# A change to a kernel

A Trainium2 kernel in raw Bass. Each change is traced through the code before it is run; then its result is given, and at the end why.

## The inputs

From the reference program:

~~~python
kernel_name = 'mk_adaln_d1_jaxref_r8_616be5'
~~~

The reference program's inputs, by name, type and shape:

~~~text
L0_attn_x: float32 [8, 512, 128]
L0_attn_Wq: float32 [128, 128]
L0_attn_Wk: float32 [128, 128]
L0_attn_Wv: float32 [128, 128]
L0_attn_Wo: float32 [128, 128]
L0_ffn_Wqkv: float32 [6, 128, 3072]
L0_ffn_q_scale: float32 [6, 64]
L0_ffn_k_scale: float32 [6, 64]
L0_ffn_Wo: float32 [6, 1024, 128]
L0_ffn_ln_g: float32 [6, 128]
L0_ffn_ln_b: float32 [6, 128]
L0_ffn_W1: float32 [6, 128, 682]
L0_ffn_b1: float32 [6, 682]
L0_ffn_W2: float32 [6, 341, 128]
L0_ffn_b2: float32 [6, 128]
L0_c: float32 [8, 128]
L0_wmod: float32 [128, 768]
~~~

## The kernel

This version passes the check below. Parts that the changes do not touch are left out, as marked.

~~~python
import concourse.bass as bass
from concourse import mybir
from contextlib import ExitStack
import numpy as np
BATCH, TOKENS, DIM = 8, 512, 128
P = 128
TILES = TOKENS // P
A_HEADS = 16
A_HDIM = DIM // A_HEADS
DEPTH, HEADS, HDIM, WINDOW = 6, 16, 64, 32
INNER = HEADS * HDIM
FF = int(DIM * 4 * 2 / 3)
PAIRS = HEADS // 2
# ... lines 14 to 20 left out
def constants():
# ... lines 22 to 30 left out
    for g in range(4):
        for hh in range(4):
            for e in range(4):
                for d in range(A_HDIM):
                    src, dst = A_HDIM * (4 * g + hh) + d, 32 * hh + A_HDIM * e + d
# ... lines 36 to 39 left out
    half = np.arange(0, HDIM, 2, dtype=f)
# ... lines 41 to 46 left out
    rope = np.zeros((2, TOKENS, 2, HDIM), f)
# ... lines 48 to 58 left out
class Tally:
# ... lines 60 to 62 left out
        self.last = [e for e in self.steady if e.endswith("'")]
    def at(self, n, name):
        if isinstance(n, int) and n == 0:
            return self.first.index(name) + 1
        if isinstance(n, int) and n == NSEQ:
            return len(self.first) + (NSEQ - 1) * len(self.steady) + self.last.index(name) + 1
        return (n - 1) * len(self.steady) + len(self.first) + self.steady.index(name) + 1
# ... lines 70 to 73 left out
class AttnTally:
# ... lines 75 to 86 left out
    def at(self, b, name):
        return self.start(b) + self.events(b).index(name) + 1
# ... lines 89 to 111 left out
FILLS = fill_order()
BY_VECTOR = ("wo0'", "wo1'", "mean'", "var'", "spread'", "up3'", "up4'", "up5'")
FILL = Tally(FILLS)
# ... lines 115 to 118 left out
def program(nc, t_in, out):
    f32, f32r, bf16 = mybir.dt.float32, mybir.dt.float32r, mybir.dt.bfloat16
    ALU, ACT, AX = mybir.AluOpType, mybir.ActivationFunctionType, mybir.AxisListType
    def need(eng, sem, value):
        if not isinstance(value, int) or value > 0:
            eng.wait_ge(sem, value)
    ctx = ExitStack()
    with ctx:
# ... lines 127 to 130 left out
        sb, _, _ = alloc(ctx)
        resT = sb("resT", [P, BATCH, TOKENS])
        ident = sb("ident", [P, P])
# ... lines 134 to 143 left out
NEWTON = 3
RSQRT_STEPS = 1 + 3 * NEWTON
def rsqrt(nc, dve, x, y, t, sem, base):
    first_guess(nc, x, y, sem)
    for i in range(NEWTON):
        newton(nc, dve, x, y, t, sem, base, i)
    dve.wait_ge(sem, base + RSQRT_STEPS)
def first_guess(nc, x, y, sem):
    i32, ALU = mybir.dt.int32, mybir.AluOpType
    nc.vector.tensor_scalar(y.bitcast(i32), x.bitcast(i32), -0.5, float(0x5F3759DF), ALU.mult, ALU.add).then_inc(sem, 1)
def newton(nc, dve, x, y, t, sem, base, i):
    ALU = mybir.AluOpType
    dve.wait_ge(sem, base + 3 * i + 1)
    nc.vector.tensor_tensor(t, y, y, ALU.mult).then_inc(sem, 1)
    dve.wait_ge(sem, base + 3 * i + 2)
    nc.vector.scalar_tensor_tensor(t, t, -0.5, x, ALU.mult, ALU.mult).then_inc(sem, 1)
    dve.wait_ge(sem, base + 3 * i + 3)
    nc.vector.scalar_tensor_tensor(y, t, 1.5, y, ALU.add, ALU.mult).then_inc(sem, 1)
def part_a(nc, t_in, alloc, need, x_attended, resT, ident, masks, causal_mask, ident_bf, mod, vecs):
# ... lines 163 to 165 left out
    with ctx:
        sb, ps, sem = alloc(ctx)
# ... lines 168 to 176 left out
        rope = sb("rope", [P, 4, TOKENS])
# ... lines 178 to 247 left out
        def _(sp):
# ... lines 249 to 251 left out
            sp.dma_start(ident[:, :], t_in["ident"]).then_inc(loaded, 16)
# ... lines 253 to 258 left out
            sp.dma_start(rope[:, :, :], t_in["a_rope"]).then_inc(loaded, 16)
            sp.dma_start(sel_raw[:, :, :], t_in["a_sel"].rearrange("p g s f -> p (g s) f")).then_inc(loaded, 16)
            sp.dma_start(xtok[:, :, :], xv).then_inc(x_in, 16)
            with nc.sync.Fori(1, BATCH) as b:
                sp.wait_ge(g_dve, A_DVE.at(b, "yt'"))
                tiles = bass.ds((b - 1) * TILES, TILES)
                sp.dma_start(x_attended[:, tiles, :], xtok[:, tiles, :]).then_inc(kept, 16)
            sp.wait_ge(g_dve, A_DVE.at(BATCH, "yt'"))
            tiles = slice((BATCH - 1) * TILES, BATCH * TILES)
            sp.dma_start(x_attended[:, tiles, :], xtok[:, tiles, :]).then_inc(kept, 16)
# ... lines 269 to 273 left out
        def _(pe):
# ... lines 275 to 277 left out
            nc.tensor.transpose(sc[1][:, 0:BATCH], c_row[:, :], ident[0:BATCH, 0:BATCH]).then_inc(tr_w, 1)
# ... lines 279 to 297 left out
            def body(b, cur, prev, nxt):
                def fill(name, body):
# ... lines 300 to 322 left out
                def scores(i):
                    h, j = units[i]
                    g, hh = divmod(h, 4)
                    if j == 0 and hh == 0:
                        pe.wait_ge(g_act, A_ACT.at(b, "g7") if g == 3 else A_ACT.start(b))
# ... lines 328 to 330 left out
                    bank, width = sc[i % 3], (j + 1) * P
# ... lines 332 to 402 left out
        def _(act):
# ... lines 404 to 411 left out
            def body(b, cur, prev, nxt):
                def out(name, *args, **kw):
                    act.wait_ge(g_fill, A_FILL.at(b, name))
# ... lines 415 to 468 left out
        def _(pool):
            nc.gpsimd.memset(values[:, :, :, :], 0.0).then_inc(val_z, 1)
            with nc.gpsimd.Fori(0, BATCH) as b:
                for u in range(NQ):
# ... lines 473 to 475 left out
                    nc.gpsimd.tensor_tensor(pr, pr, rden[:, u % 2, :].rearrange("p (h o) -> p h o", o=1)
                                            .broadcast_to([P, 4, w]), ALU.mult).then_inc(scaled, 1)
        @block.vector
        def _(dve):
            nc.vector.memset(vecs[:, :, :], 0.0).then_inc(vec_z, 1)
            dve.wait_ge(ev_w, 1)
            for i in range(2):
                src = wT[:, i, :].rearrange("p (a two) -> p a two", two=2)
                dst = wT[:, 4 + i, :].rearrange("p (a two) -> p a two", two=2)
                nc.vector.tensor_scalar(dst[:, :, 0:1], src[:, :, 1:2], -1.0, None, ALU.mult).then_inc(rot_w, 1)
                nc.vector.tensor_copy(dst[:, :, 1:2], src[:, :, 0:1]).then_inc(rot_w, 1)
# ... lines 487 to 495 left out
            nc.vector.tensor_scalar(both, both, 1.0, None, ALU.add).then_inc(mod_d, 1)
            nc.vector.tensor_scalar(sgn[:, :, :], gates, 0.0, 2.0, ALU.is_ge, ALU.mult).then_inc(mod_d, 1)
            dve.wait_ge(mod_d, 2)
            nc.vector.tensor_scalar(sgn[:, :, :], sgn[:, :, :], -1.0, None, ALU.add).then_inc(mod_d, 1)
            dve.wait_ge(mod_d, 3)
            nc.vector.tensor_tensor(gates, gates, sgn[:, :, :], ALU.mult).then_inc(mod_d, 1)
            dve.wait_ge(mod_d, 4)
            nc.vector.scalar_tensor_tensor(gates, gates, 0.25, sgn[:, :, :], ALU.max, ALU.mult).then_inc(mod_d, 1)
            dve.wait_ge(mod_d, 5)
            dve.wait_ge(x_in, 16)
            def body(b, cur, prev, nxt):
                def norm(seq, ahead, part):
                    base = norms_before(b, ahead) * 9
                    root = norms_before(b, ahead) * RSQRT_STEPS
# ... lines 510 to 512 left out
                    if part == 1:
# ... lines 514 to 518 left out
                        nc.vector.tensor_scalar(var[:, :].rearrange("p (t o) -> p t o", o=1), mv[:, :, 1:2], 1e-5, None,
                                                ALU.add).then_inc(st, 1)
# ... lines 521 to 524 left out
                    if part == 2 + NEWTON:
                        dve.wait_ge(rstd_d, root + RSQRT_STEPS)
                        for j in range(TILES):
                            nc.vector.tensor_scalar(xn[:, j:j + 1, :], xtok[:, bass.ds(seq * TILES + j, 1), :], mv[:, j, 0:1],
                                                    rstd[:, j:j + 1], ALU.subtract, ALU.mult).then_inc(nrm, 1)
# ... lines 530 to 535 left out
                for i in range(NU + LAG + 1):
# ... lines 537 to 539 left out
                    if prev and i == 10:
                        dve.wait_ge(g_fill, A_FILL.at(b, "yt'"))
                        xb = xtok[:, bass.ds((b - 1) * TILES, TILES), :]
                        nc.vector.tensor_tensor(xb, gbank("yt'")[:, :].rearrange("p (t f) -> p t f", t=TILES), xb,
                                                ALU.add).then_inc(g_dve, 1)
# ... lines 545 to 548 left out
                    if nxt and i == 19:
                        if prev:
                            dve.wait_ge(g_fill, A_FILL.at(b, "h2'"))
# ... lines 552 to 555 left out
                    if nxt and 28 <= i < 32:
                        name, (c, r) = ("q", "qr", "k", "kr")[i - 28], divmod(i - 28, 2)
                        dve.wait_ge(g_fill, A_FILL.at(b, name))
                        nc.vector.tensor_tensor((rot1, rot2)[r][:, c, :], gbank(name)[:, :], rope[:, i - 28, :],
                                                ALU.mult).then_inc(g_dve, 1)
                        if r:
                            dve.wait_ge(*gfree(b, name))
                            nc.vector.tensor_tensor(rot1[:, c, :], rot1[:, c, :], rot2[:, c, :], ALU.add).then_inc(rope_a, 1)
# ... lines 564 to 582 left out
def part_b(nc, t_in, alloc, need, resT, ident, win_mask, ident_bf, vecs):
# ... lines 584 to 586 left out
    with ctx:
        sb, ps, sem = alloc(ctx)
# ... lines 589 to 595 left out
        rope0 = sb("rope0", [P, 2, TILES, 2, HDIM])
        rope = sb("rope_b", [P, 2, TILES, 2, HDIM])
        qks = sb("qks", [P, 2, HDIM])
        mean_w = sb("mean_w", [P, P])
        xa_hi = sb("xa_hi", [P, WINDOW + TOKENS], f32r)
# ... lines 601 to 610 stand in the diff
        prob = [sb(f"prob_b{i}", [P, PAIRS, 2, KEYS]) for i in range(2)]
        rmax = sb("rmax", [P, 2, PAIRS])
        rsum = sb("rsum", [P, PAIRS, 2])
        rinv = sb("rinv", [P, PAIRS, 2])
        pT = sb("pT", [P, PAIRS, P])
        vown = sb("vown", [P, 2, 2, PAIRS, HDIM])
        vmoved = sb("vmoved", [P, 3, PAIRS, HDIM])
        otok = sb("otok_b", [P, PAIRS, 2, HDIM])
        oT = sb("oT_b", [P, PAIRS, TOKENS])
        first_raw = oT[:, :, :].rearrange("p q t -> p (q t)")
        x1 = sb("x1", [P, TOKENS])
# ... lines 622 to 625 left out
        dev = hid[:, 1, :].rearrange("p (t f) -> p t f", t=TILES)
        proj = [ps(f"proj{c}", [P, INNER]) for c in range(2)]
# ... lines 628 to 631 left out
        zeroed = sem("zeroed")
        w_hi_done = sem("w_hi_done"); w_lo_done = sem("w_lo_done")
        x_hi_done = sem("x_hi_done"); x_lo_done = sem("x_lo_done")
        moved = sem("moved"); add_done = sem("add_done")
        pe_passed = sem("pe_passed"); sp_passed = sem("sp_passed")
# ... lines 637 to 643 stand in the diff
        prob_done = sem("prob_done")
        xs_done = sem("xs_done"); xq_done = sem("xq_done")
        h_done = sem("h_done")
        vec_done = sem("vec_done"); res_done = sem("res_done")
        block = ctx.enter_context(nc.Block())
        wqkv = t_in["L0_ffn_Wqkv"]
        half_tokens = TOKENS // 2
        stage = [[(slice(0, 64), WINDOW, 0, half_tokens), (slice(64, P), WINDOW + 1, 0, half_tokens - 1)],
                 [(slice(0, 64), WINDOW + half_tokens, half_tokens, half_tokens),
                  (slice(64, P), WINDOW + half_tokens, half_tokens - 1, half_tokens)]]
# ... lines 654 to 658 left out
        def free_before(n, name):
            kind = FILL.first if isinstance(n, int) and n == 0 else \
                FILL.last if isinstance(n, int) and n == NSEQ else FILL.steady
            i = kind.index(name)
            for k in range(i - 1, -1, -1):
                if bank_of(kind[k]) == bank_of(name):
                    e = kind[k]
                    return (dve_free, DVE_FREE.at(n, e)) if e in BY_VECTOR else (act_free, ACT_FREE.at(n, e))
            if kind is FILL.first:
# ... lines 668 to 670 left out
        def _(sp):
            sp.dma_start(rope0[:, :, :, :, :], t_in["b_rope"]).then_inc(consts_in, 16)
            def load_qks(layer):
                for c, name in enumerate(("L0_ffn_q_scale", "L0_ffn_k_scale")):
                    sp.dma_start(qks[:, c, :], t_in[name][layer, :].broadcast_to([P, HDIM])).then_inc(qks_in, 16)
            load_qks(bass.ds(0, 1))
            def load_wo(layer):
                src = t_in["L0_ffn_Wo"][layer, :, :]
                sp.dma_start(wo[:, 0, :, :], src.rearrange("l (c p) f -> p (l c) f", p=P)).then_inc(wo_in, 16)
                for s in range(2):
                    sp.dma_start(wo[64 * s:64 * s + 64, 1, :, :],
                                 src.rearrange("l (c s p) f -> s p (l c) f", s=2, p=64)[1 - s, :, :, :]).then_inc(wo_in, 16)
# ... lines 683 to 687 left out
            for s in range(BATCH):
                chunk = slice(s * WCHUNK, (s + 1) * WCHUNK)
                sp.dma_start(first_raw[:, chunk], wqkv[0, :, chunk]).then_inc(raw_in, 16)
            load_wo(bass.ds(0, 1))
            load_ffn(bass.ds(0, 1))
            def body(n, cur, prev):
                for j in range(TILES):
                    if cur and j == 0:
# ... lines 696 to 702 stand in the diff
                        if j == 1:
                            sp.wait_ge(fill, FILL.at(n, "wo1'"))
                            load_wo(layer)
                        if j == 3:
                            sp.wait_ge(fill, FILL.at(n, "down'"))
                            load_ffn(layer)
                    if cur:
                        sp.wait_ge(act_free, ACT_FREE.at(n, f"V{j}1"))
                        sp.sem_inc(sp_passed, 1)
                        if j or prev:
                            sp.wait_ge(fill, FILL.at(n, f"O{(j - 1) % TILES}1" + ("" if j else "'")))
                        own, before = vown[:, j % 2, :, :, :], vown[:, 1 - j % 2, :, :, :]
                        for dst, k, rows, src, b in ((64, 0, 64, own[0:64], 1), (0, 0, 64, own[64:P], 1),
# ... lines 716 to 718 left out
                            sp.dma_start(vmoved[dst:dst + rows, k, :, :], src[:, b, :, :]).then_inc(moved, 16)
            pipelined(sp, nc.sync, body)
        @block.tensor
        def _(pe):
            pe.wait_ge(zeroed, 6)
            def body(n, cur, prev):
                m = n - 1
                parity = (n // BATCH) % 2
                def begin(name):
                    need(pe, *free_before(n, name))
                    return ring[bank_of(name)]
                def split_product(bank, x_cols, w_cols):
                    nc.tensor.matmul(bank, xa_hi[:, x_cols], w_cols(w_hi), start=True, stop=False)
                    nc.tensor.matmul(bank, xa_hi[:, x_cols], w_cols(w_lo), start=False, stop=False)
                    return nc.tensor.matmul(bank, xa_lo[:, x_cols], w_cols(w_hi), start=False, stop=True)
                def project(j, q, c):
                    if j == 0 and c == 0:
                        pe.wait_ge(x_lo_done, 2 + q * 4)
                        pe.wait_ge(w_lo_done, BATCH + q)
                    if j == 2 and c == 0:
# ... lines 739 to 745 stand in the diff
                            return w[:, bass.ds(par, 1), off:off + 512]
                        last = split_product(proj[c][:, k * 512:(k + 1) * 512], xcols, cols)
                    last.then_inc(proj_full, 1)
                def values(t, b):
                    start = WINDOW + t * P
                    bank = begin(f"V{t}{b}")
                    def cols(w):
                        return w[:, bass.ds(parity, 1), 2 * INNER:3 * INNER].rearrange(
                            "p o (q h d) -> p (o q) h d", h=2, d=HDIM)[:, :, b, :]
                    split_product(bank[:, :], slice(start, start + P), cols).then_inc(fill, 1)
                def transpose_probs(t, mark):
                    pe.wait_ge(prob_done, (m if mark else n) * 4 + t + 1)
                    for i in range(2):
                        bank = begin(f"P{t}{i}{mark}")
                        for p in range(4):
                            last = nc.tensor.transpose(bank[:, p * P:(p + 1) * P], prob[t % 2][:, 4 * i + p, :, :].rearrange("p s k -> p (s k)"), ident[:, :])
                        last.then_inc(fill, 1)
                def weigh(t, mark):
                    pe.wait_ge(act_free, ACT_FREE.at(n, f"P{t}1{mark}"))
                    pe.wait_ge(moved, ((m if mark else n) * 4 + t + 1) * 7 * 16)
                    for s in range(2):
                        bank = begin(f"O{t}{s}{mark}")[:, :].rearrange("p (q k) -> p q k", q=PAIRS)
                        pe.sem_inc(pe_passed, 1)
                        for p in range(PAIRS):
                            for w in range(4):
# ... lines 771 to 773 left out
                                last = nc.tensor.matmul(
                                    bank[32 * w:32 * w + 32, p, :], pT[64 * s:64 * s + 64, p, 32 * w:32 * w + 32],
                                    v[64 * s:64 * s + 64, :], start=True, stop=True)
                        last.then_inc(fill, 1)
                def turn(t, mark):
                    pe.wait_ge(act_free, ACT_FREE.at(n, f"O{t}1{mark}"))
                    for i in range(2):
                        bank = begin(f"Q{t}{i}{mark}")
                        for p in range(4):
                            last = nc.tensor.transpose(bank[:, p * P:(p + 1) * P],
                                                       otok[:, 4 * i + p, :, :].rearrange("p s d -> p (s d)"), ident[:, :])
                        last.then_inc(fill, 1)
                def feed_down():
                    pe.wait_ge(w2_in, n * 32)
                    pe.wait_ge(dve_free, DVE_FREE.at(n, "up5'"))
                    bank = begin("down'")
                    for i, (o, w) in enumerate(FFC):
                        last = nc.tensor.matmul(bank[:, :], w2[0:w, i, :], hid[0:w, i, :], start=(i == 0), stop=(i == 2))
                    last.then_inc(fill, 1)
# ... lines 793 to 803 stand in the diff
                    if k == 0:
                        need(pe, sub_done, n * 4 + j)
                        for s in range(2):
                            mask = win_mask[j].rearrange("p (o k) -> p o k", o=1).broadcast_to([P, PAIRS, KEYS])
                            nc.tensor.matmul(scr[:, s, :, :], ident_bf, mask, start=True, stop=True)
                    else:
                        pe.sem_inc(pe_passed, 1)
                    for p in range(4 * k, 4 * k + 4):
                        for b in range(2):
                            for w in range(4):
                                s = b ^ (w // 2)
                                rows = slice(64 * b, 64 * b + 64)
# ... lines 816 to 824 left out
                def output(i):
                    pe.wait_ge(wo_in, n * 48)
                    pe.wait_ge(act_free, ACT_FREE.at(n, "Q31'"))
                    bank = begin(f"wo{i}'")
                    for p in range(PAIRS):
                        ot = oT[:, p, :].rearrange("p (t i k) -> p t i k", t=TILES, i=2)[:, :, i, :]
                        last = nc.tensor.matmul(bank[:, 0:TOKENS // 2], wo[:, i, p, :], ot, start=(p == 0),
                                                stop=(p == PAIRS - 1))
                    last.then_inc(fill, 1)
                def feed_up(pieces):
                    pe.wait_ge(w1_in, n * 16)
                    pe.wait_ge(h_done, m + 1)
                    for i in pieces:
                        o, w = FFC[i % 3]
                        o += FF if i < 3 else 0
                        bank = begin(f"up{i}'")
                        nc.tensor.matmul(bank[0:w, :], w1[:, o:o + w], xc[:, :], start=True, stop=True).then_inc(fill, 1)
                for j in range(TILES):
                    t, mark = (j - 1) % TILES, "'" if j == 0 else ""
                    on = prev if j == 0 else cur
                    ahead = (j + 1, n) if j < TILES - 1 else (0, n + 1)
                    if prev and j == 3:
                        feed_up((0, 1))
                    if cur:
                        project(*ahead, 0)
# ... lines 850 to 853 left out
                    if cur:
                        transpose_qk(j, 0)
                        if j == 1:
                            project(*ahead, 1)
                            transpose_qk(j, 1)
                        else:
                            transpose_qk(j, 1)
                            project(*ahead, 1)
# ... lines 862 to 870 left out
                    if prev and j == 2:
                        pe.wait_ge(xq_done, m + 1)
                        bank = begin("var'")
                        for i in range(TILES):
                            last = nc.tensor.matmul(bank[:, i:i + 1], xq[:, i * P:(i + 1) * P], mean_w[:, 0:1],
                                                    start=True, stop=True)
                        last.then_inc(fill, 1)
# ... lines 878 to 885 left out
                    if prev and j == 1:
                        pe.wait_ge(xs_done, n * 2)
                        bank = begin("mean'")
                        nc.tensor.matmul(bank[:, :], mean_w[:, :], xs[:, :], start=True, stop=True).then_inc(fill, 1)
                    if prev and j == 2:
                        pe.wait_ge(spread_done, m + 1)
                        bank = begin("spread'")
                        for i in range(TILES):
                            last = nc.tensor.transpose(bank[:, i * P:(i + 1) * P], dev[:, i, :], ident[:, :])
                        last.then_inc(fill, 1)
# ... lines 896 to 905 left out
        def _(act):
            act.wait_ge(zeroed, 6)
            def stage_hi(seq, half):
                for rows, col, tok, width in stage[half]:
# ... lines 910 to 915 left out
            for s in range(BATCH):
                chunk = slice(s * WCHUNK, (s + 1) * WCHUNK)
                split_hi(slice(0, 1), chunk, BATCH * 16, first_raw[:, chunk].rearrange("p (o f) -> p o f", o=1))
            stage_hi(slice(0, 1), 0)
            def body(n, cur, prev):
                m = n - 1
                def empty(name, dst, src=None):
                    act.wait_ge(fill, FILL.at(n, name))
                    nc.scalar.activation(dst, ring[bank_of(name)][:, :] if src is None else src, ACT.Copy).then_inc(act_free, 1)
                def squares_of(j, q, c):
                    act.wait_ge(proj_full, q * 8 + 2 * j + c + 1)
                    need(act, ss_done, q * 8 + 2 * j + c)
                    nc.scalar.activation(squares[:, :], proj[c][:, :], ACT.Square).then_inc(sq_done, 1)
# ... lines 929 to 931 left out
                for j in range(TILES):
                    t, mark = (j - 1) % TILES, "'" if j == 0 else ""
                    on = prev if j == 0 else cur
                    ahead = (j + 1, n) if j < TILES - 1 else (0, n + 1)
                    def qk_out(k):
                        for c, dst in enumerate((qT[:, 4 * k:4 * k + 4, :],
                                                 kT[:, 4 * k:4 * k + 4, WINDOW + j * P:WINDOW + (j + 1) * P])):
                            name = f"T{j}{2 * k + c}"
                            empty(name, dst, ring[bank_of(name)][:, :].rearrange("p (q k) -> p q k", q=4))
                    def values_out(b):
                        name = f"V{j}{b}"
                        if b == 0:
                            need(act, moved, (n * 4 + j) * 7 * 16)
                        empty(name, vown[:, j % 2, b, :, :],
                              ring[bank_of(name)][:, :].rearrange("p (q d) -> p q d", q=PAIRS))
                    if prev and j == 3:
                        for i in range(3):
                            w = FFC[i][1]
                            act.wait_ge(fill, FILL.at(n, f"up{i}'"))
                            nc.scalar.activation(hid[0:w, i, :], ring[bank_of(f"up{i}'")][0:w, :], ACT.Gelu,
                                                 bias=vec[0:w, 6 + i:7 + i]).then_inc(act_free, 1)
                    if cur:
                        squares_of(*ahead, 0)
                        qk_out(0)
                        squares_of(*ahead, 1)
                    if cur:
                        qk_out(1)
                    if prev and j == 1:
                        act.wait_ge(dve_free, DVE_FREE.at(n, "wo1'"))
# ... lines 961 to 981 left out
                    if prev and j == 2:
                        act.wait_ge(vec_done, n)
                        act.wait_ge(dve_free, DVE_FREE.at(n, "spread'"))
# ... lines 985 to 991 left out
                    if prev and j == 1:
                        act.wait_ge(dve_free, DVE_FREE.at(n, "mean'"))
# ... lines 994 to 1001 left out
                    if prev and j == 3:
                        act.wait_ge(fill, FILL.at(n, "down'"))
# ... lines 1004 to 1007 left out
        def _(pool):
# ... lines 1009 to 1015 left out
            def split_lo(parity, off, count, src=None):
                pool.wait_ge(w_hi_done, count)
                nc.gpsimd.tensor_tensor(w_lo[:, parity, off], w_raw[:, :].rearrange("p (o f) -> p o f", o=1) if src is None else src,
                                        w_hi[:, parity, off].bitcast(f32), ALU.subtract).then_inc(w_lo_done, 1)
            def load_vec(layer):
                nc.gpsimd.tensor_copy(vec[:, :].rearrange("p (v o) -> p v o", o=1), vecs[:, :, layer]).then_inc(vec_done, 1)
            for s in range(BATCH):
                chunk = slice(s * WCHUNK, (s + 1) * WCHUNK)
# ... lines 1024 to 1061 stand in the diff
                            pr, pr, rinv[:, :, :].rearrange("p q (s o) -> p q s o", o=1).broadcast_to([P, PAIRS, 2, KEYS]),
                            ALU.mult).then_inc(prob_done, 1)
                        if j == 1:
                            split_lo(bass.ds((n // BATCH + 1) % 2, 1), bass.ds((n % BATCH) * WCHUNK, WCHUNK), n + 1 + BATCH)
                if prev:
                    seq = bass.ds((n - 1) % BATCH, 1)
                    pool.wait_ge(act_free, ACT_FREE.at(n, "down'"))
                    nc.gpsimd.tensor_tensor(resT[:, seq, :], xc[:, :].rearrange("p (o t) -> p o t", o=1),
                                            x1[:, :].rearrange("p (o t) -> p o t", o=1), ALU.add).then_inc(res_done, 1)
# ... lines 1071 to 1074 left out
        def _(dve):
            dve.wait_ge(zeroed, 6)
            dve.wait_ge(consts_in, 16)
            def stage_lo(seq, half, count):
                for i, (rows, col, tok, width) in enumerate(stage[half]):
                    dve.wait_ge(x_hi_done, count + i + 1)
                    nc.vector.tensor_tensor(xa_lo[rows, col:col + width], resT[rows, seq, tok:tok + width],
                                            xa_hi[rows, col:col + width].bitcast(f32), ALU.subtract).then_inc(x_lo_done, 1)
# ... lines 1083 to 1134 stand in the diff
                        return ap.rearrange("p o (t i k) -> p (o t) i k", t=TILES, i=2)[:, :, i, :]
                    nc.vector.tensor_tensor(part(r3(x1[:, :])),
# ... lines 1137 to 1148 stand in the diff
                    if prev and j == 1 and not cur:
                        dve.wait_ge(res_done, n - 1)
# ... lines 1151 to 1159 stand in the diff
                        stage_lo(bass.ds(n % BATCH, 1), 1, 2 + n * 4)
                    if cur and j == 2:
# ... lines 1162 to 1170 stand in the diff
                        dve.wait_ge(max_done, n * 4 + j + 1)
                        nc.vector.tensor_tensor(
# ... lines 1173 to 1178 stand in the diff
                    if prev and j == 2:
                        dve.wait_ge(fill, FILL.at(n, "spread'"))
                        nc.vector.tensor_tensor(xc[:, :], xc[:, :], ring[bank_of("spread'")][:, :], ALU.mult).then_inc(dve_free, 1)
                    if prev and j == 3:
                        for i in range(3):
                            w = FFC[i][1]
                            name = f"up{3 + i}'"
                            dve.wait_ge(act_free, ACT_FREE.at(n, f"up{i}'"))
                            dve.wait_ge(fill, FILL.at(n, name))
# ... lines 1188 to 1208 stand in the diff
    ALU, ACT = mybir.AluOpType, mybir.ActivationFunctionType
    ctx = ExitStack()
    with ctx:
        sb, ps, sem = alloc(ctx)
        yt = [ps(f"yt{i}", [P, TOKENS]) for i in range(2)]
# ... lines 1214 to 1222 left out
        def _(pe):
            for b in range(BATCH):
                pe.wait_ge(scaled, b + 1)
                need(pe, added, b - 1)
                for j in range(TILES):
                    last = nc.tensor.transpose(yt[b % 2][:, j * P:(j + 1) * P], resT[:, b, j * P:(j + 1) * P], ident[:, :])
                last.then_inc(turned, 1)
        @block.vector
        def _(dve):
            for b in range(BATCH):
# ... lines 1233 to 1235 left out
                nc.vector.tensor_tensor(xb, yt[b % 2][:, :].rearrange("p (t f) -> p t f", t=TILES), xb, ALU.add).then_inc(added, 1)
        @block.sync
        def _(sp):
            for b in range(BATCH):
                tiles = slice(b * TILES, (b + 1) * TILES)
                sp.dma_start(xtok[:, tiles, :], x_attended[:, tiles, :]).then_inc(x_back, 16)
# ... lines 1242 to 1264 left out
~~~

## The check

Each version is built for the chip and then run in the instruction-level simulator with its race detector on. The run must end, and the outputs must be finite and agree with the reference within bounds. A version can fail by a data race, a semaphore race, a deadlock, NaN or inf, wrong values, a read of memory that it has not written, or a refusal by the build. The simulator fills memory that was never written with NaN and refuses most reads of bytes that still belong to an earlier tile. The race detector takes semaphore waits and drains, with what follows from them, as order. Queue order serves between TensorE's matmuls and transposes, except in the row-tile case below; on another engine it does not order a compute instruction's write after an earlier compute instruction's read, whatever the distance. It also counts as data races, when nothing orders them, two engines on one PSUM bank and 32-partition quadrant, reads included; two matmuls from different row tiles of one tiling mode into one bank and quadrant; and two Pool instructions in which different Q7 cores both read or both write the same 16 partitions, the cores being counted from each operand's start partition. A wait on an engine's compute instruction covers its earlier compute instructions. Most reads of SBUF or PSUM bytes last written under another tensor's name are refused, padding included.

## Change 1, to the kernel above

~~~diff
--- before.py
+++ after.py
@@ -601,10 +601,9 @@
         xa_lo = sb("xa_lo", [P, WINDOW + TOKENS], f32r)
         squares = sb("squares", [P, INNER])
         sums = sb("sums", [P, 2 * HEADS + TILES])
-        rnorm = sb("rnorm", [P, 2 * HEADS + TILES])
+        rnorm = sb("rnorm", [P, 2, 2 * HEADS + TILES])
         rtmp = sb("rtmp", [P, 2 * HEADS + TILES])
-        qkn = sb("qkn", [P, 2, INNER])
-        rc = sb("rc", [P, 2, INNER])
+        rc = sb("rc", [P, 2, 2, INNER])
         rs = sb("rs", [P, 2, INNER])
         qT = sb("qT", [P, PAIRS, P])
         kT = sb("kT", [P, PAIRS, WINDOW + TOKENS])
@@ -637,7 +636,7 @@
         rope_done = sem("rope_done")
         proj_full = sem("proj_full"); sq_done = sem("sq_done"); ss_done = sem("ss_done")
         clamp_done = sem("clamp_done"); spread_done = sem("spread_done")
-        rn_done = sem("rn_done"); qkn_done = sem("qkn_done"); rc_done = sem("rc_done"); rs_done = sem("rs_done")
+        rn_done = sem("rn_done"); straight_done = sem("straight_done"); turned_done = sem("turned_done"); unit_done = sem("unit_done")
         fill = sem("fill"); act_free = sem("act_free"); dve_free = sem("dve_free")
         scr_full = sem("scr_full"); max_done = sem("max_done"); sub_done = sem("sub_done")
         exp_done = sem("exp_done"); sum_done = sem("sum_done"); inv_done = sem("inv_done")
@@ -696,7 +695,7 @@
                         sp.wait_ge(w_lo_done, BATCH + n)
                         src = wqkv[bass.ds((n // BATCH + 1) % DEPTH, 1), :, bass.ds((n % BATCH) * WCHUNK, WCHUNK)]
                         sp.dma_start(w_raw[:, :], src.rearrange("l p f -> p (l f)")).then_inc(raw_in, 16)
-                        sp.wait_ge(rope_done, n * 3 + 3)
+                        sp.wait_ge(rope_done, n * 6 + 6)
                         load_qks(bass.ds(((n + 1) // BATCH) % DEPTH, 1))
                     if cur and prev:
                         layer = bass.ds(n // BATCH, 1)
@@ -739,7 +738,7 @@
                         pe.wait_ge(x_lo_done, 4 + q * 4)
                     xcols = slice(WINDOW + j * P, WINDOW + (j + 1) * P)
                     par = (q // BATCH) % 2
-                    need(pe, qkn_done, q * 8 + 2 * j + c - 1)
+                    need(pe, turned_done, q * 8 + 2 * j + c - 1)
                     for k in range(2):
                         off = c * INNER + k * 512
                         def cols(w, off=off):
@@ -793,11 +792,11 @@
                 def transpose_qk(j, i):
                     k, c = divmod(i, 2)
                     if k == 0:
-                        pe.wait_ge(add_done, n * 8 + 2 * j + c + 1)
+                        pe.wait_ge(unit_done, n * 8 + 2 * j + c + 1)
                     bank = begin(f"T{j}{i}")
                     for p in range(4):
                         o = (4 * k + p) * P
-                        last = nc.tensor.transpose(bank[:, p * P:(p + 1) * P], rc[:, c, o:o + P], ident[:, :])
+                        last = nc.tensor.transpose(bank[:, p * P:(p + 1) * P], rc[:, j % 2, c, o:o + P], ident[:, :])
                     last.then_inc(fill, 1)
                 def score(j, k):
                     pe.wait_ge(act_free, ACT_FREE.at(n, f"T{j}{2 * k + 1}"))
@@ -1024,38 +1023,42 @@
                 split_lo(slice(0, 1), chunk, s + 1, first_raw[:, chunk].rearrange("p (o f) -> p o f", o=1))
             load_vec(slice(0, 1))
             def body(n, cur, prev):
-                def make_rope(q):
-                    need(pool, rs_done, q * 8)
-                    need(pool, rc_done, q * 8)
+                def make_rope(half, q):
+                    tiles = slice(2 * half, 2 * half + 2)
+                    need(pool, turned_done, q * 8 - 4 + 4 * half)
                     pool.wait_ge(qks_in, q * 32 + 32)
-                    nc.gpsimd.tensor_tensor(rope[:, 0, :, :, :], rope0[:, 0, :, :, :],
-                                            qks[:, :, :].rearrange("p (o c) d -> p o c d", o=1).broadcast_to([P, TILES, 2, HDIM]), ALU.mult).then_inc(rope_done, 1)
+                    nc.gpsimd.tensor_tensor(rope[:, 0, tiles, :, :], rope0[:, 0, tiles, :, :],
+                                            qks[:, :, :].rearrange("p (o c) d -> p o c d", o=1).broadcast_to([P, 2, 2, HDIM]), ALU.mult).then_inc(rope_done, 1)
                     for s in range(2):
                         h, o = slice(32 * s, 32 * s + 32), slice(32 - 32 * s, 64 - 32 * s)
-                        nc.gpsimd.tensor_tensor(rope[:, 1, :, :, h], rope0[:, 1, :, :, h],
-                                                qks[:, :, o].rearrange("p (o c) d -> p o c d", o=1).broadcast_to([P, TILES, 2, HDIM // 2]), ALU.mult).then_inc(rope_done, 1)
-                    pool.wait_ge(rope_done, q * 3 + 3)
-                def turned_half(j, q):
+                        nc.gpsimd.tensor_tensor(rope[:, 1, tiles, :, h], rope0[:, 1, tiles, :, h],
+                                                qks[:, :, o].rearrange("p (o c) d -> p o c d", o=1).broadcast_to([P, 2, 2, HDIM // 2]), ALU.mult).then_inc(rope_done, 1)
+                def add_halves(j, q):
                     for c in range(2):
-                        u = 2 * j + c
-                        pool.wait_ge(qkn_done, q * 8 + u + 1)
-                        need(pool, add_done, q * 8 + u - 1)
-                        src = qkn[:, c, :].rearrange("p (h s d) -> p h s d", h=HEADS, s=2)
-                        dst = rs[:, c, :].rearrange("p (h s d) -> p h s d", h=HEADS, s=2)
-                        tab = rope[:, 1, j, c, :].rearrange("p (o s d) -> p o s d", o=1, s=2)
-                        for s in range(2):
-                            ins = nc.gpsimd.tensor_tensor(dst[:, :, s, :], src[:, :, 1 - s, :],
-                                                          tab[:, :, s, :].broadcast_to([P, HEADS, HDIM // 2]),
-                                                          ALU.mult)
-                        ins.then_inc(rs_done, 1)
+                        u = q * 8 + 2 * j + c
+                        pool.wait_ge(turned_done, u + 1)
+                        nc.gpsimd.tensor_tensor(rc[:, j % 2, c, :], rc[:, j % 2, c, :], rs[:, c, :], ALU.add).then_inc(add_done, 1)
+                def scale_heads(j, q):
+                    pool.wait_ge(rn_done, (q * 4 + j + 1) * RSQRT_STEPS)
+                    for c in range(2):
+                        pool.wait_ge(add_done, q * 8 + 2 * j + c + 1)
+                        dst = rc[:, j % 2, c, :].rearrange("p (h d) -> p h d", h=HEADS)
+                        nc.gpsimd.tensor_tensor(dst, dst, rnorm[:, j % 2, c * HEADS:(c + 1) * HEADS].rearrange(
+                            "p (h o) -> p h o", o=1).broadcast_to([P, HEADS, HDIM]), ALU.mult).then_inc(unit_done, 1)
                 if isinstance(n, int) and n == 0:
-                    make_rope(0)
-                    turned_half(0, 0)
+                    make_rope(0, 0)
+                    make_rope(1, 0)
+                    add_halves(0, 0)
+                    scale_heads(0, 0)
                 if cur:
                     for j in range(TILES):
+                        ahead = (j + 1, n) if j < TILES - 1 else (0, n + 1)
+                        if j == 2:
+                            make_rope(0, n + 1)
+                        add_halves(*ahead)
                         if j == 3:
-                            make_rope(n + 1)
-                        turned_half(*((j + 1, n) if j < TILES - 1 else (0, n + 1)))
+                            make_rope(1, n + 1)
+                        scale_heads(*ahead)
                         pool.wait_ge(inv_done, n * 4 + j + 1)
                         pr = prob[j % 2][:, :, :, :]
                         nc.gpsimd.tensor_tensor(
@@ -1083,52 +1086,48 @@
             stage_lo(slice(0, 1), 0, 0)
             def body(n, cur, prev):
                 m = n - 1
-                def norms_of(j, q, layer_norm=False):
+                def turns_of(j, q):
                     for c in range(2):
-                        dve.wait_ge(sq_done, q * 8 + 2 * j + c + 1)
+                        u = q * 8 + 2 * j + c
+                        dve.wait_ge(sq_done, u + 1)
                         nc.vector.tensor_reduce(sums[:, c * HEADS:(c + 1) * HEADS],
                                                 squares[:, :].rearrange("p (h d) -> p h d", h=HEADS),
                                                 AX.X, ALU.add).then_inc(ss_done, 1)
+                        if c == 0:
+                            dve.wait_ge(rope_done, q * 6 + (3 if j < 2 else 6))
+                        need(dve, unit_done, u - 3)
+                        src = proj[c][:, :].rearrange("p (h s d) -> p h s d", h=HEADS, s=2)
+                        nc.vector.tensor_tensor(
+                            rc[:, j % 2, c, :].rearrange("p (h d) -> p h d", h=HEADS),
+                            proj[c][:, :].rearrange("p (h d) -> p h d", h=HEADS),
+                            rope[:, 0, j, c:c + 1, :].broadcast_to([P, HEADS, HDIM]), ALU.mult).then_inc(straight_done, 1)
+                        need(dve, add_done, u - 1)
+                        dst = rs[:, c, :].rearrange("p (h s d) -> p h s d", h=HEADS, s=2)
+                        tab = rope[:, 1, j, c, :].rearrange("p (o s d) -> p o s d", o=1, s=2)
+                        nc.vector.tensor_tensor(dst, src[:, :, ::-1, :], tab.broadcast_to([P, HEADS, 2, HDIM // 2]),
+                                                ALU.mult).then_inc(turned_done, 1)
+                def norms_of(j, q, layer_norm=False):
                     dve.wait_ge(ss_done, q * 8 + 2 * j + 2)
                     ss = sums[:, 0:2 * HEADS]
                     nc.vector.tensor_scalar(ss, ss, 1e-24, None, ALU.max).then_inc(clamp_done, 1)
                     if layer_norm:
                         variance()
                     dve.wait_ge(clamp_done, q * 4 + j + 1)
+                    need(dve, unit_done, q * 8 + 2 * j - 2)
                     w = 2 * HEADS + (TILES if layer_norm else 0)
-                    rsqrt(nc, dve, sums[:, 0:w], rnorm[:, 0:w], rtmp[:, 0:w], rn_done, (q * 4 + j) * RSQRT_STEPS)
+                    rsqrt(nc, dve, sums[:, 0:w], rnorm[:, j % 2, 0:w], rtmp[:, 0:w], rn_done, (q * 4 + j) * RSQRT_STEPS)
                     if layer_norm:
-                        spread()
+                        spread(j % 2)
                 def variance():
                     dve.wait_ge(fill, FILL.at(n, "var'"))
                     nc.vector.tensor_scalar(sums[:, 2 * HEADS:], ring[bank_of("var'")][:, 0:TILES], 1e-5, None, ALU.add)\
                       .then_inc(dve_free, 1)
                     dve.wait_ge(dve_free, DVE_FREE.at(n, "var'"))
-                def spread():
-                    nc.vector.tensor_copy(dev, rnorm[:, 2 * HEADS:].rearrange("p (t o) -> p t o", o=1).broadcast_to([P, TILES, P]))\
+                def spread(buf):
+                    nc.vector.tensor_copy(dev, rnorm[:, buf, 2 * HEADS:].rearrange("p (t o) -> p t o", o=1).broadcast_to([P, TILES, P]))\
                       .then_inc(spread_done, 1)
                 def r3(ap):
                     return ap.rearrange("p (o t) -> p o t", o=1)
-                def normalise(c, j, q):
-                    u = q * 8 + 2 * j + c
-                    need(dve, rs_done, u - 1)
-                    nc.vector.tensor_tensor(
-                        qkn[:, c, :].rearrange("p (h d) -> p h d", h=HEADS),
-                        proj[c][:, :].rearrange("p (h d) -> p h d", h=HEADS),
-                        rnorm[:, c * HEADS:(c + 1) * HEADS].rearrange("p (h o) -> p h o", o=1).broadcast_to([P, HEADS, HDIM]),
-                        ALU.mult).then_inc(qkn_done, 1)
-                def straight_half(c, j, q):
-                    if j == 0 and c == 0:
-                        dve.wait_ge(rope_done, q * 3 + 3)
-                    dve.wait_ge(qkn_done, q * 8 + 2 * j + c + 1)
-                    nc.vector.tensor_tensor(
-                        rc[:, c, :].rearrange("p (h d) -> p h d", h=HEADS),
-                        qkn[:, c, :].rearrange("p (h d) -> p h d", h=HEADS),
-                        rope[:, 0, j, c:c + 1, :].broadcast_to([P, HEADS, HDIM]), ALU.mult).then_inc(rc_done, 1)
-                def add_halves(c, j, q):
-                    dve.wait_ge(rs_done, q * 8 + 2 * j + c + 1)
-                    dve.wait_ge(rc_done, q * 8 + 2 * j + c + 1)
-                    nc.vector.tensor_tensor(rc[:, c, :], rc[:, c, :], rs[:, c, :], ALU.add).then_inc(add_done, 1)
                 def add_attention(i):
                     dve.wait_ge(fill, FILL.at(n, f"wo{i}'"))
                     def part(ap):
@@ -1137,12 +1136,8 @@
                                             ring[bank_of(f"wo{i}'")][:, 0:TOKENS // 2].rearrange("p (t k) -> p t k", t=TILES),
                                             part(resT[:, seq, :]), ALU.add).then_inc(dve_free, 1)
                 if isinstance(n, int) and n == 0:
+                    turns_of(0, 0)
                     norms_of(0, 0)
-                    for c in range(2):
-                        normalise(c, 0, 0)
-                        straight_half(c, 0, 0)
-                    for c in range(2):
-                        add_halves(c, 0, 0)
                 seq = bass.ds(m % BATCH, 1)
                 for j in range(TILES):
                     ahead = (j + 1, n) if j < TILES - 1 else (0, n + 1)
@@ -1151,9 +1146,10 @@
                         add_attention(0)
                         add_attention(1)
                     if prev and cur and j == 1:
+                        dve.wait_ge(vec_done, n)
                         add_attention(0)
                     if cur:
-                        norms_of(*ahead, j == 2 and prev)
+                        turns_of(*ahead)
                     if prev and cur and j == 1:
                         add_attention(1)
                     if cur and j == 0:
@@ -1162,9 +1158,9 @@
                         stage_lo(bass.ds((n + 1) % BATCH, 1), 0, 4 + n * 4)
                     if prev and not cur and j == 2:
                         variance()
-                        rsqrt(nc, dve, sums[:, 2 * HEADS:], rnorm[:, 2 * HEADS:], rtmp[:, 2 * HEADS:], rn_done,
+                        rsqrt(nc, dve, sums[:, 2 * HEADS:], rnorm[:, 1, 2 * HEADS:], rtmp[:, 2 * HEADS:], rn_done,
                               (n * 4 + 1) * RSQRT_STEPS)
-                        spread()
+                        spread(1)
                     if cur:
                         dve.wait_ge(scr_full, n * 4 + j + 1)
                         nc.vector.tensor_reduce(rmax[:, :, :], scr[:, :, :, :], AX.X, ALU.max).then_inc(max_done, 1)
@@ -1173,6 +1169,7 @@
                             prob[j % 2][:, :, :, :].rearrange("p q s k -> p s q k"), scr[:, :, :, :],
                             rmax[:, :, :].rearrange("p s (q o) -> p s q o", o=1).broadcast_to([P, 2, PAIRS, KEYS]),
                             ALU.subtract).then_inc(sub_done, 1)
+                        norms_of(*ahead, j == 2 and prev)
                     if prev and j == 1:
                         dve.wait_ge(fill, FILL.at(n, "mean'"))
                         nc.vector.tensor_tensor(xc[:, :], xs[:, :], ring[bank_of("mean'")][:, :], ALU.subtract).then_inc(dve_free, 1)
@@ -1188,21 +1185,11 @@
                             nc.vector.scalar_tensor_tensor(hid[0:w, i, :], ring[bank_of(name)][0:w, :], vec[0:w, 3 + i:4 + i],
                                                            hid[0:w, i, :], ALU.add, ALU.mult).then_inc(dve_free, 1)
                     if cur:
-                        dve.wait_ge(rn_done, (ahead[1] * 4 + ahead[0] + 1) * RSQRT_STEPS)
-                        normalise(0, *ahead)
                         dve.wait_ge(exp_done, n * 4 + j + 1)
                         nc.vector.tensor_reduce(rsum[:, :, :], prob[j % 2][:, :, :, :], AX.X, ALU.add).then_inc(sum_done, 1)
-                    if cur:
-                        normalise(1, *ahead)
                         dve.wait_ge(sum_done, n * 4 + j + 1)
                         need(dve, prob_done, n * 4 + j)
                         nc.vector.reciprocal(rinv[:, :, :], rsum[:, :, :]).then_inc(inv_done, 1)
-                        for c in range(2):
-                            dve.wait_ge(fill, FILL.at(n, f"T{j}{2 + c}"))
-                            straight_half(c, *ahead)
-                    if cur:
-                        for c in range(2):
-                            add_halves(c, *ahead)
             pipelined(dve, nc.vector, body)
 def part_c(nc, out, alloc, need, x_attended, resT, ident, mod):
     f32 = mybir.dt.float32
~~~

### Trace

1. The diff in order.
 - Buffers: `rnorm` and `rc` gain a buffer index and `qkn` goes. Space: `rc` 8 to 16 KiB per partition, `qkn` minus 8 KiB, `rnorm` plus 144 bytes.
 - Semaphores: `qkn_done`, `rc_done`, `rs_done` become `straight_done`, `turned_done`, `unit_done`. The number is unchanged.
 - SP: `qks` reload waits `rope_done >= n*6+6`.
 - PE: `project` waits on `turned_done`; `transpose_qk` waits on `unit_done` and reads `rc[:, j % 2, c]`.
 - Pool: `make_rope` in halves; `add_halves` and new `scale_heads` replace `turned_half`.
 - DVE: `turns_of` multiplies raw `proj` by the tables; `norms_of` moves behind the `scr` subtraction; `normalise`, `straight_half`, `add_halves` go, with the waits on `rs_done`, `rc_done` and `fill T{j}{2+c}`. A `vec_done` wait is added at j=1.

2. Values. Old: (proj·rnorm)·table, then the halves added. New: proj·table, halves added, then times `rnorm[:, j%2, c*HEADS:...]` per head. The factor is constant over a head's 64 columns, so it factors out. `src[:, :, ::-1, :]` gives slot s the source 1-s, as the two old Pool instructions did. Equal up to rounding.

3. Operand legality. The turned product reads PSUM `[P,16,2,32]` with steps 64, -32, 1, plus an SBUF table with step 0: one PSUM tensor input, three free dimensions, like the printed `scr` subtraction. The Trainium skill records a VectorE SBUF read stepping backwards, in its section on partitions from dim 0; this one is in PSUM, within a row. That the builder takes a slice of -1 is not shown and remains a small risk. Pool's new operands are all SBUF and start at partition 0, so cores match.

4. `proj` banks. For unit u = 8q+2j+c PE waits `turned_done >= u-1`, so unit u-2, the last in `proj[c]`, is finished. u=0,1: no wait. u=2: 1. u=9 (q=1, j=0, c=1): 8. Is ACT's square reader covered too? DVE waits `sq_done >= u+1` before both products, and turned follows straight on DVE, so `turned_done` covers all three readers. ACT and DVE never share these banks at once.

5. `rs` and `rc`. DVE writes `rs[c]` after `add_done >= u-1`, so unit u-2 is added. It writes `rc[j%2,c]` after `unit_done >= u-3`, so unit u-4, the same slot two tiles back, is scaled. But who holds it back from PE's transpose of that slot? The `fill T` wait is gone. DVE writes tile t during iteration t-1, having waited in iteration t-2 for `scr_full` of tile t-2. Those scores wait on `act_free` of T{j}{2k+1}, which ACT gives only after the transposes. Each transpose of tile t-2 is therefore complete. Ordered.

6. Pool in place. `add_halves` waits `turned_done >= u+1`, which covers straight too. `scale_heads` waits `add_done >= u+1`, so the same-engine read after write, which the skill's GPSIMD page asks to be waited on across cores, is waited on anyway. PE waits `unit_done >= u+1` for c=0 and c=1 at k=0; k=1 inherits both.

7. `rnorm`. For tile t, `unit_done >= 2t-2` means tiles through t-2 are scaled, which frees slot t%2. t=1: 0; t=2: 2; t=4: 6. Pool waits `(t+1)*RSQRT_STEPS`. The layer-norm columns are used when ahead is (3, n), slot 1, and `spread(1)` reads slot 1. The epilogue names slot 1 with base `(n*4+1)`, following tile (0, NSEQ). Right.

8. Rope. Half 0 ends at `6q+3`, half 1 at `6q+6`; DVE asks 3 for j<2 and 6 otherwise. Half 0 for q=n+1 waits `turned_done >= 8n+4`: tiles 0 and 1 of n are read. Half 1 waits `8n+8`, placed after `add_halves(0, n+1)` needed 8n+10. SP's reload waits for both halves of n, made by body n-1, and supplies `qks_in` at j=0 before Pool asks for it at j=2. q=0 gives -4 and 0, skipped. No cycle.

9. Order once inherited from `rs_done`. DVE writes `x1` at j=1; Pool reads it in the residual add ending body n-1. `add_done` in iteration 0 reaches only adds preceding that residual. Does anything else cover it? The new `dve.wait_ge(vec_done, n)` does: the initial load gives 1, and each later `load_vec` call can only lie in lines 1071 to 1074, behind the residual add. n=1 has no earlier residual; n=2 needs the load of body 1. Without `cur`, `res_done >= n-1` serves. The same wait covers `xc`, and `hid` through `act_free` of down'. `vec` at j=3 is ordered through ACT's own wait.

10. Same-engine reuse on DVE. The next `sums` reduce follows a finished `rsqrt`, which ends in a wait. `rmax` and `rsum` are rewritten only after a later `rn_done` wait that covers subtraction and reciprocal. `rnorm` columns 32 to 35, read by `spread`, are rewritten a body later, after `fill` of spread', for which PE waited on `spread_done`. All closed.

11. Cycles. Iteration j: PE project(ahead) needs `turned_done` of tile j, done in iteration j-1. Transposes of tile j need Pool's scaling, which needs DVE's `norms_of(j)` from iteration j-1, ahead of its `exp_done` wait. Pool then waits `inv_done(j)`, which DVE gives without needing Pool's later work. These finish.

12. One cycle remains a question. At j=2 the freeing of `var'` now comes after DVE waits `scr_full`; before, it came earlier. If PE needs the `var'` bank for a fill preceding `score(2,1)`, it stops. `var'` is filled after lines 862 to 870, and score calls and ring order are left out (862 to 870, 878 to 885, FILLS). ACT empties all four T fills early, which suits scores ahead of `var'`; not settled by printed lines.

13. Weighing. No certain fault was found. The riskiest new access is DVE's write to `rc` over a slot PE transposed, closed by the wait on `scr_full`; then the `x1` write, closed by `vec_done`. What remains is the moved `var'` freeing and the reversed slice. The forecast is a pass.

Verdict before the run: it passes the check (chance of passing: 72 in 100).

### Result

The version passed the check. It also gave the right result on a Trainium2 chip.

## Why change 1 passed

A near version failed with a data race:

~~~text
RaceCondition: Single-core race (core 0)
WRITE(x1) without proper synchronization with prior op READ(x1) which is Pool instruction #221, but this WRITE is only synchronized with Pool instructions through #220.
Prior Instruction I-8142 :  PL TensorTensor out=[dt.float32@resT_set:R[Pool_tmp_8149][[4096, 128], [1, 512]]] in=[dt.float32@xc_set:[[512, 128], [1, 512]], dt.float32@x1_set:[[512, 128], [1, 512]]] op=AluOpType.add  update:S[res_done]++1
[cut]
~~~

From that version to this one:

~~~diff
--- before.py
+++ after.py
@@ -1147,4 +1147,5 @@
                         add_attention(1)
                     if prev and cur and j == 1:
+                        dve.wait_ge(vec_done, n)
                         add_attention(0)
                     if cur:
~~~

The place most easily broken is `add_attention(0)` at j=1, where DVE writes `x1`. Pool's residual add, which gives `res_done`, reads `x1` at the end of the previous body.

Before the change, DVE ended iteration 0 with `dve.wait_ge(rs_done, ...)` for tile 1. Pool issued that `turned_half` after the residual add, so the wait covered it. The change moves the adding to Pool. In iteration 0 DVE now waits at most for `add_done` 8n+2, `unit_done` 8n, `rope_done` 6n+3 and `prob_done` 4n, all issued before that residual. The first wait beyond it, `add_done` 8n+3, stands in `turns_of(2, n)`, after `add_attention(0)`.

The near version lacked `dve.wait_ge(vec_done, n)`. Its message names Pool's add reading `x1` as #221 and says the write is ordered only through #220. That #220 is likely the j=3 probability product with `prob_done`. The added wait needs the n-th `load_vec`. The steady-body call is in left-out lines; the message and the pass fit its coming after the residual.

The deciding rule is the checker's, in the message: a write needs semaphore waits or drains, or what follows from them, reaching another engine's prior read. The shown operations have no earlier residual at n=1, so n=2 is the first exposed body.

The trace in hindsight. The forecast was right. Step 9 decided it: it asked what orders the `x1` write after Pool's read, found that `add_done` does not reach it, and closed it with `vec_done`. Recounted against the code: `turned_done` 8 for u=9, `unit_done` 0, 2 and 6 for tiles 1, 2 and 4, rope waits 8n+4 and 8n+8, and 144 bytes for `rnorm`. Step 9 placed the later `load_vec` in left-out lines, and step 12 left the freeing of `var'` open because score order and `FILLS` are left out. Step 3 left the reversed PSUM slice open. The pass settles that the build takes the slice and that no deadlock occurs in the simulator; the correct chip run supports both there.

To carry over. When a change moves work to another engine and drops a completion wait, list the other buffers that wait also ordered, here `x1`. Then check that a remaining wait, placed before the write, reaches past the last read.
